# A change to a kernel

A Trainium2 kernel in raw Bass. Each change is traced through the code before it is run; then its result is given, and at the end why.

## The inputs

From the reference program:

~~~python
kernel_name = 'mk_conv_attn_hybrid_d4_conv_nhwc96_4543e3'
~~~

The reference program's inputs, by name, type and shape:

~~~text
x: float32 [4, 64, 64, 96]
L0_conv_in_proj_w: float32 [384, 96]
L0_conv_conv_w: float32 [192, 1, 3, 3]
L0_conv_conv_b: float32 [192]
L0_conv_x_proj_w: float32 [4, 38, 192]
L0_conv_dt_w: float32 [4, 192, 6]
L0_conv_dt_b: float32 [4, 192]
L0_conv_A_logs: float32 [768, 16]
L0_conv_Ds: float32 [768]
L0_conv_ln_w: float32 [192]
L0_conv_ln_b: float32 [192]
L0_conv_out_proj_w: float32 [96, 192]
L1_conv_in_proj_w: float32 [384, 96]
L1_conv_conv_w: float32 [192, 1, 3, 3]
L1_conv_conv_b: float32 [192]
L1_conv_x_proj_weight: float32 [4, 38, 192]
L1_conv_dt_projs_weight: float32 [4, 192, 6]
L1_conv_dt_projs_bias: float32 [4, 192]
L1_conv_A_logs: float32 [768, 16]
L1_conv_Ds: float32 [768]
L1_conv_ln_gamma: float32 [192]
L1_conv_ln_beta: float32 [192]
L1_conv_out_proj_w: float32 [96, 192]
L2_attn_Wqkv: float32 [96, 288]
L2_attn_bqkv: float32 [288]
L2_attn_Wff: float32 [96, 96]
L2_attn_bff: float32 [96]
L2_ffn_W1: float32 [384, 96]
L2_ffn_b1: float32 [384]
L2_ffn_W2: float32 [96, 384]
L2_ffn_b2: float32 [96]
L3_attn_Wqkv: float32 [96, 288]
L3_attn_bqkv: float32 [288]
L3_attn_Wff: float32 [96, 96]
L3_attn_bff: float32 [96]
L3_ffn_W1: float32 [384, 96]
L3_ffn_b1: float32 [384]
L3_ffn_W2: float32 [96, 384]
L3_ffn_b2: float32 [96]
~~~

## The kernel

This version passes the check below. Parts that the changes do not touch are left out, as marked.

~~~python
from contextlib import ExitStack
import concourse.bass as bass
from concourse import mybir
ALU = mybir.AluOpType
ACT = mybir.ActivationFunctionType
F32 = mybir.dt.float32
BF16 = mybir.dt.bfloat16
F16 = mybir.dt.float16
F8 = mybir.dt.float8e5
CH = 96
SIDE = 64
L = SIDE * SIDE
PAD = SIDE + 2
D = 2 * CH
NS = 16
RANK = 6
K = 4
TAPS = 9
HID = 4 * CH
HT = HID // 128
T = 1024
B = 512
NCH = L // T
STEPS = K * NCH
DB = 32
NQ = NS // 4
NG = 3
GT = 2 * NQ
NT = NG * GT
NP = NT // 2
TAIL = NCH - 1
RS, RH, RD, RP = 2, 3, 3, 4
C8 = L // B
ROWS = B // SIDE
XD = CH
XROWS = CH + RANK
YB, SLOT, PB, SB = 0, 1, 5, 6
# ... lines 38 to 44 stand in the diff
def windows(order):
    out = [[("pre", 0)]]
    for s in range(len(order) + 1):
        p, r = divmod(s, 4)
# ... lines 49 to 56 left out
        attn = [("attn", n) for n in layers]
        post = [("post", s - 1)] if s else []
# ... lines 59 to 78 stand in the diff
        self.saves, self.outs, self.loads = n["saves"], n["outs"], n["loads"]
        self.loaded, self.saved = loaded, saved
def jobs_of(order, plan):
    flat = [job for jobs in plan for job in jobs]
    done = {"pre": 0, "post": 0, "attn": 0, "saves": 0, "outs": 0, "loads": 0}
    out, held = {}, None
    for i, (kind, n) in enumerate(flat):
        follows = flat[i + 1] if i + 1 < len(flat) else None
        loaded = saved = False
        if kind == "pre":
            b, l = order[n]
            loaded = l == 0 or held != b
# ... lines 91 to 96 stand in the diff
            b, l = divmod(n, 2)
            loaded = held != b
            saved = l == 0 and follows != ("attn", n + 1)
# ... lines 100 to 143 left out
SUMS = (1, 3, 0, 2, K)
SUM_AT = (0, 2, 4, 8, 10)
# ... lines 146 to 151 stand in the diff
    nb = a["x"].shape[0]
    order = scan_order(nb)
    plan = windows(order)
    NSC = len(order)
    W = NSC * STEPS
# ... lines 157 to 161 left out
    x_d = dram("x_d", [nb, CH, L])
    t_d = dram("t_d", [nb, 2, CH, L])
    bc_d = dram("bc_d", [2, 2 * NS, T])
    ctx = ExitStack()
    with ctx:
        def sb(name, shape, dt=F32):
            return ctx.enter_context(nc.sbuf_tensor(name, shape, dt))
        def sem(name):
            return ctx.enter_context(nc.semaphore(name))
        def after(e, s, n):
            if n > 0:
# ... lines 173 to 181 stand in the diff
        dec = sb("dec", [128, RD, T])
        hs = sb("hs", [128, RH, T])
        pr = sb("pr", [128, RP, T])
        crep = sb("crep", [128, NQ, T])
# ... lines 186 to 192 stand in the diff
        wz = sb("wz", [CH, 2, D])
        cb = sb("cb", [CH, 2, 2])
        xp = sb("xp", [CH, 2, 2, K, XROWS])
# ... lines 196 to 227 left out
        g2 = sb("g2", [CH, 1])
        rstd = sb("rstd", [CH, 1])
# ... lines 230 to 247 stand in the diff
        selb_f = durf[0:CH, 384:896].rearrange("p (q n) -> p q n", q=NQ)
        neg_f = durf[0:CH, 896:1088].rearrange("p (v n) -> p v n", v=2)
        w1_f = durf[0:CH, 1088:1856].rearrange("p (l n) -> p l n", l=2)
        w2_f = durf[:, 1856:2432].rearrange("p (l m n) -> p l m n", l=2, m=HT)
# ... lines 252 to 255 left out
        ps = ctx.enter_context(nc.psum_tensor("ps", [128, 8, B], F32))
# ... lines 257 to 259 left out
        def lane(c, overlapped):
            return lanes[0 if overlapped else c % LANES]
        def through(m, c, overlapped):
# ... lines 263 to 275 stand in the diff
            return v.rearrange("p (r w) -> p r w", w=SIDE)
        w_in = sem("w_in")
# ... lines 278 to 280 left out
        xd_p, xd_a = sem("xd_p"), sem("xd_a")
        s_a, sub_p = sem("s_a"), sem("sub_p")
        z_p, z_a = sem("z_p"), sem("z_a")
        sp_a = sem("sp_a")
        du_g = sem("du_g")
        c_out = sem("c_out")
# ... lines 287 to 299 left out
        x_in = sem("x_in")
        st_v = sem("st_v")
        gn_v, gn_p, gn_a = sem("gn_v"), sem("gn_p"), sem("gn_a")
        nz_a = sem("nz_a")
        cu_p = sem("cu_p")
# ... lines 305 to 315 stand in the diff
        x_out = sem("x_out")
        ac_p, as_a, av_p, ar_a, at_v = sem("ac_p"), sem("as_a"), sem("av_p"), sem("ar_a"), sem("at_v")
# ... lines 318 to 324 left out
        o_out = sem("o_out")
        after_wait_p, after_wait_v, after_wait_a = sem("after_wait_p"), sem("after_wait_v"), sem("after_wait_a")
        before = jobs_of(order, plan)
# ... lines 328 to 352 left out
        def landed(m, c, one, of_lane, size, overlapped):
            return (one, size * (m + 1)) if overlapped else (of_lane[c % LANES], size * (c // LANES + 1))
# ... lines 355 to 359 left out
        def _(sp):
# ... lines 361 to 392 left out
            def load_x(done, src):
                after(sp, cu_p, C8 * UNITS * done.pre)
                after(sp, x_out, 16 * done.saves)
                after(sp, o_out, 16 * done.outs)
                sp.wait_ge(set_g, 1)
                sp.dma_start(xb[:, 1:1 + SIDE, 1:1 + SIDE], rows(src)).then_inc(x_in, 16)
# ... lines 399 to 411 left out
                            sp.dma_start(z_d[j].rearrange("(h p) t -> p h t", h=2)[:, :, cols], cst[:, 1]).then_inc(uz_out, 16)
                    yield
# ... lines 414 to 426 stand in the diff
                    if k == K:
                        src, dst = u_d[j][ch, B * c:B * (c + 1)], buf[:, h, :]
                    elif l == 0 and k % 2 == 1:
                        src = y_d[j, k][ch, :].rearrange("p (w r) -> p w r", r=SIDE)[:, :, ROWS * c:ROWS * (c + 1)]
                        dst = buf[:, h, :].rearrange("p (w r) -> p w r", r=ROWS)
                    else:
                        src, dst = y_d[j, k][ch, B * c:B * (c + 1)], buf[:, h, :]
                    sp.dma_start(dst, src).then_inc(arrived, 16)
            def post(j, overlapped):
                b, l = order[j]
                done = before["post", j]
                sp.wait_ge(y_out, 32 * NG * STEPS * (j + 1))
                after(sp, uz_out, 32 * C8 * done.pre)
                after(sp, fy_a, C8 * done.attn)
# ... lines 441 to 465 stand in the diff
                            arrived, _ = landed(m, c, zq_in, zqt_in, 32, overlapped)
                            for h in range(2):
                                sp.dma_start(lane(c, overlapped).zq[:, h, :], z_d[j][CH * h:CH * (h + 1), B * c:B * (c + 1)]).then_inc(arrived, 16)
                        if s == 38 and done.saved:
                            sp.wait_ge(px_v, m + 1)
                            sp.dma_start(rows(x_d[b])[:, ROWS * c:ROWS * (c + 1), :], chunk(c)).then_inc(x_out, 16)
                    yield
            def attn(N, overlapped):
# ... lines 474 to 480 left out
                for tick in range(a1_ticks(overlapped)):
                    for c in range(C8):
                        if overlapped and tick - a1_every(overlapped) * c == 6:
                            sp.wait_ge(at_v, M + c + 1)
                            sp.dma_start(t_d[b, l][:, B * c:B * (c + 1)], tnl[c % 2][0:CH, :]).then_inc(t_out[c % 2], 16)
# ... lines 486 to 491 left out
                for tick in range(A2_TICKS):
                    if overlapped and tick < C8:
                        after(sp, ao_p, M + tick - 1)
                        sp.wait_ge(kv_p, 2 * (M + C8))
                        sp.dma_start(tnl[tick % 2][0:CH, :], t_d[b, l][:, B * tick:B * (tick + 1)]).then_inc(t_in[tick % 2], 16)
                    yield
                for tick in range(ff_ticks(overlapped)):
                    for c in range(C8):
                        if tick - ff_every(overlapped) * c == 17 and (l == 1 or done.saved):
                            sp.wait_ge(fx_g, M + c + 1)
                            to, landed = (out[b], o_out) if l else (x_d[b], x_out)
                            sp.dma_start(rows(to)[:, ROWS * c:ROWS * (c + 1), :], chunk(c)).then_inc(landed, 16)
                    yield
            stages = {"pre": pre, "post": post, "attn": attn}
            def load_u(w):
                s, k, c = w // STEPS, w % STEPS // NCH, w % NCH
                l = order[s][1]
                need = 2 * (c + 1) if k == 0 else C8
                for h in range(2):
                    after(sp, ga_a, 2 * (w - 1) + h + 1)
                    sp.wait_ge(uz_out, 32 * (C8 * s + need))
                    ch = slice(CH * h, CH * (h + 1))
                    t0 = image_block(l, k, c, T)
                    if l == 0 and k % 2 == 1:
                        src = rows(u_d[s][ch, :])[:, :, t0 // SIDE:(t0 + T) // SIDE]
                        dst = ust[:, h, :].rearrange("p (h w) -> p h w", h=SIDE)
# ... lines 518 to 533 stand in the diff
                after(sp, exp_a, GT * (G - 1))
                after(sp, scan_v, GT * (G - 1))
                for j in range(2):
# ... lines 537 to 539 left out
                    sp.dma_start(dtr[:, 2 * (G % 2) + j, :], src.unsqueeze(1).to_broadcast([DB, 4, T])).then_inc(dt_in[G % 2], 16)
                for j in range(2):
                    h, jj = divmod(2 * g + j, NG)
                    sp.wait_ge(du_g, 2 * w + h + 1)
                    src = us[DB * jj:DB * (jj + 1), half(h, w), :]
                    sp.dma_start(dur[:, 2 * (G % 2) + j, :], src.unsqueeze(1).to_broadcast([DB, 4, T])).then_inc(du_in[G % 2], 16)
            def store_y(g, w):
# ... lines 547 to 549 left out
                for hf in range(2):
                    t0 = image_block(order[s][1], k, 2 * c + hf, B)
                    sp.dma_start(y_d[s, k][2 * DB * g:2 * DB * (g + 1), t0:t0 + B],
# ... lines 553 to 559 stand in the diff
            for w in range(W):
                if w % STEPS == 0:
                    side = beside(plan[w // STEPS + 1], stages, True)
                if w % STEPS == STEPS - 1:
                    run(side)
                for i in range(NT):
                    if i == 0:
                        load_group(1, w)
                    if i == 1:
                        load_b(w)
                        load_c(NQ - 1, w)
                        if w + 1 < W and (w == 0 or (w + 1) % STEPS == 0):
                            load_u(w + 1)
                    if i == 6 and w + 2 < W and (w + 2) % STEPS:
                        load_u(w + 2)
                    if i == 4 and w:
                        store_y(2, w - 1)
                    if i == 8:
                        load_group(2, w)
                    if i == 12:
                        store_y(0, w)
# ... lines 581 to 588 stand in the diff
                            load_c((i - 19) // 2, w + 1)
                    next(side, None)
# ... lines 591 to 593 left out
            sp.wait_ge(o_out, 16 * C8 * nb)
        @block.tensor
        def _(pe):
# ... lines 597 to 602 left out
            def pre(j, overlapped):
# ... lines 604 to 608 left out
                for tick in range(PRE_GN):
                    if tick == 6:
                        pe.wait_ge(gn_v, 4 * done.pre + 1)
                        pe.matmul(ps[0:CH, SB, 0:1], grp[:, :], mv[:, 0:1], start=True, stop=True).then_inc(gn_p, 1)
                    if tick == 8:
                        pe.wait_ge(gn_v, 4 * done.pre + 3)
                        pe.matmul(ps[0:CH, SB + 1, 0:1], grp[:, :], g2[:, :], start=True, stop=True).then_inc(gn_p, 1)
# ... lines 616 to 639 left out
            def post(j, overlapped):
# ... lines 641 to 643 left out
                if not overlapped:
                    pe.wait_ge(scan_v, W * NT)
                for tick in range(post_ticks(overlapped)):
                    for c in range(C8):
                        s = tick - post_every(overlapped) * c
                        m = C8 * done.post + c
# ... lines 650 to 657 stand in the diff
                            for h in range(2):
                                v = buf[:, h, :]
# ... lines 660 to 663 left out
                            mm.then_inc(sm_p, 1)
                        if s == 15:
                            if overlapped:
                                pe.wait_ge(ys_a, m + 1)
                            else:
                                pe.wait_ge(yt_v, c + 1)
# ... lines 670 to 679 left out
                        if s == 35:
                            pe.wait_ge(pg_g, m + 1)
# ... lines 682 to 685 left out
            def attn(N, overlapped):
# ... lines 687 to 747 left out
                for tick in range(ff_ticks(overlapped)):
                    for c in range(C8):
# ... lines 750 to 759 left out
                        if s in (6, 7, 8):
# ... lines 761 to 763 left out
                            if r == 2:
                                pe.wait_ge(f1_a, HT * m + 1)
# ... lines 766 to 768 left out
                        if s == 12:
                            pe.wait_ge(fc_a, m + 1)
                            pe.wait_ge(f1_a, HT * m + 2)
# ... lines 772 to 778 left out
            def x_dbl(hf, w):
                s, k = w // STEPS, w % STEPS // NCH
                l = order[s][1]
                pe.wait_ge(ga_a, 2 * w + 2)
                after(pe, z_a, 4 * w + 2 * hf)
                for h in range(2):
                    mm = pe.matmul(ps[0:XROWS, PB, :], xp[:, l, h, k, :], us[:, half(h, w), B * hf:B * (hf + 1)],
                                   start=(h == 0), stop=(h == 1))
                mm.then_inc(xd_p, 1)
            def residue(r, hf, w):
                pe.wait_ge(s_a, 6 * w + 3 * hf + r + 1)
                pe.matmul(ps[0:CH, PB, :], neg[:, r, :], sbc[:, w % 2, B * hf:B * (hf + 1)],
                          start=False, stop=True, skip_group_check=True).then_inc(sub_p, 1)
            def steps(h, hf, w):
                s, k = w // STEPS, w % STEPS // NCH
                if h == 0:
                    pe.wait_ge(s_a, 6 * w + 3 * hf + 3)
# ... lines 796 to 802 stand in the diff
                if i == 0:
                    pe.wait_ge(s_a, 6 * w + 6)
# ... lines 805 to 809 left out
            def reduce2(m):
# ... lines 811 to 815 left out
                for hf in range(2):
                    for j in range(2):
                        strip = 2 * hf + j
# ... lines 819 to 824 stand in the diff
                    residue(0, hf, w)
                    residue(1, hf, w)
                    steps(0, hf, w)
                    steps(1, hf, w)
# ... lines 829 to 834 stand in the diff
                if w % STEPS == STEPS - 1:
                    run(side)
                for i in range(NT):
                    n = w * NT + i
                    if n + 1 < W * NT and not on_pool(n + 1):
                        fill(n + 1)
# ... lines 841 to 854 stand in the diff
            run(beside(plan[NSC + 1], stages, False))
        @block.scalar
        def _(act):
# ... lines 858 to 861 left out
            def pre(j, overlapped):
                b, l = order[j]
                done = before["pre", j]
                N = done.pre
                for _ in range(x_lead(done, overlapped)):
                    yield
                for tick in range(PRE_GN):
                    if tick == 9:
                        act.wait_ge(gn_p, 2 * N + 2)
                        act.activation(rstd[:, :], ps[0:CH, SB + 1, 0:1], ACT.Ln, bias=eps[:, :]).then_inc(gn_a, 1)
                        act.wait_ge(gn_a, 2 * N + 1)
                        act.activation(rstd[:, :], rstd[:, :], ACT.Exp, scale=-0.5).then_inc(gn_a, 1)
                    if 11 <= tick < 15:
                        act.wait_ge(gn_v, 4 * N + 4)
                        if l == 1:
                            act.wait_ge(x_out, 16 * done.saves)
                        for c in (2 * (tick - 11), 2 * (tick - 11) + 1):
                            act.activation(chunk(c), chunk(c), ACT.Identity, scale=rstd[:, :], bias=nbias[:, :]).then_inc(nz_a, 1)
                    yield
                for tick in range(conv_ticks(overlapped)):
                    for c in range(C8):
                        n = C8 * N + c
                        for v in range(UNITS):
                            if tick == unit_tick(c, v, overlapped) + 1:
# ... lines 886 to 891 left out
                                else:
                                    act.activation(cst[:, 1, v // 2, :], ps[0:CH, SB, :], ACT.Identity).then_inc(ev_a, 1)
# ... lines 894 to 900 left out
            def post(j, overlapped):
                b, l = order[j]
                N = before["post", j].post
# ... lines 904 to 929 left out
            def attn(N, overlapped):
# ... lines 931 to 935 left out
                for tick in range(a1_ticks(overlapped)):
                    for c in range(C8):
# ... lines 938 to 950 left out
                        if s in (7, 8):
# ... lines 952 to 954 left out
                            act.activation(v.kvs[:, 2 * r:2 * r + 2, :], ps[:, v.bank + r, 0:2 * D].rearrange("p (t n) -> p t n", n=D),
                                           ACT.Identity).then_inc(kv_a, 1)
# ... lines 957 to 959 left out
                for tick in range(ff_ticks(overlapped)):
                    for c in range(C8):
# ... lines 962 to 974 left out
                        if s in (7, 8, 9):
                            r = s - 7
                            act.wait_ge(f1_p, HT * m + r + 1)
                            act.activation(v.h16[:, r, :], ps[:, v.bank + r % 2, :], ACT.Identity).then_inc(f1_a, 1)
                        if s == 10:
                            for r in range(HT):
                                act.wait_ge(f1_a, HT * m + r + 1)
                                act.activation(v.h16[:, r, :], v.h16[:, r, :], ACT.Relu, bias=b1q[:, l, r:r + 1]).then_inc(fh_a, 1)
                            act.wait_ge(fh_a, HT * (m + 1))
                            after(act, f2_p, through(m, c, overlapped))
                            act.sem_inc(after_wait_a, 1)
                            act.activation(v.hq, v.h16, ACT.Identity, saturate=False).then_inc(fc_a, 1)
                        if s == 13:
                            act.wait_ge(f2_p, m + 1)
                            after(act, fx_g, through(m, c, overlapped))
                            act.activation(v.y16, ps[0:CH, v.bank + 1, :], ACT.Identity).then_inc(fy_a, 1)
                            act.wait_ge(fy_a, m + 1)
                            act.activation(v.y16, v.y16, ACT.Identity, bias=b2q[:, l:l + 1]).then_inc(fb_a, 1)
                    yield
            stages = {"pre": pre, "post": post, "attn": attn}
# ... lines 995 to 1001 stand in the diff
                    ins = act.activation(dst, src, ACT.Identity)
# ... lines 1003 to 1011 stand in the diff
                else:
                    after(act, fill_p, others(NT * (w - 1)))
# ... lines 1014 to 1023 stand in the diff
                act.sem_inc(after_wait_a, 1)
                act.preload_act_table(ACT.Softplus)
                act.wait_ge(z_a, 4 * w + 4)
                for h in range(2):
                    v = de[:, half(h, w), :]
                    act.activation(v, v, ACT.Softplus, bias=dtb[:, order[s][1], k, h:h + 1]).then_inc(sp_a, 1)
                act.preload_act_table_set("natural_log_exp_and_others")
            def decay(n):
                w, i = divmod(n, NT)
                s, k = w // STEPS, w % STEPS // NCH
                G = n // GT
                if i % GT == 0:
                    act.wait_ge(dt_in[G % 2], 32 * (G // 2 + 1))
# ... lines 1037 to 1043 left out
                act.activation(to, dtr[:, 2 * (G % 2) + i % 2, :], ACT.Exp,
                               scale=ac[:, order[s][1], k, i:i + 1]).then_inc(exp_a, 1)
            def keep(n):
                w, i = divmod(n, NT)
                if w % NCH < TAIL:
                    act.wait_ge(scan_v, n + 1)
                    act.activation(carry[:, i:i + 1], hs[:, n % RH, T - 1:T], ACT.Identity).then_inc(carry_a, 1)
            def collect(E):
                w, g = divmod(E, NG)
                s, k = w // STEPS, w % STEPS // NCH
                act.wait_ge(red_p, NP * w + NQ * (g + 1))
                after(act, y_out, 32 * E)
# ... lines 1056 to 1061 stand in the diff
                for hf in range(2):
                    states_in(hf, w)
                    for r in range(3):
                        split(r, hf, w)
                    keep_z(0, hf, w)
                    keep_z(1, hf, w)
# ... lines 1068 to 1073 stand in the diff
                if w % STEPS == 0:
                    side = beside(plan[w // STEPS + 1], stages, True)
                if w % STEPS == STEPS - 1:
                    run(side)
                for i in range(NT):
# ... lines 1079 to 1085 left out
                    if i == 3 and w:
                        collect(NG * w - 1)
# ... lines 1088 to 1105 stand in the diff
        @block.vector
        def _(dve):
# ... lines 1108 to 1117 left out
            dve.tensor_tensor(dsum[:, :, :], ds_k[:, :, 0, :], ds_k[:, :, 1, :], ALU.add).then_inc(set_v, 1)
            for k in range(2, K):
                dve.wait_ge(set_v, k - 1)
                dve.tensor_tensor(dsum[:, :, :], dsum[:, :, :], ds_k[:, :, k, :], ALU.add).then_inc(set_v, 1)
# ... lines 1122 to 1131 left out
            dve.memset(sd[CH:CH + 1, 2048:3072], 1.0).then_inc(set_v, 1)
            def pre(j, overlapped):
                b, l = order[j]
                done = before["pre", j]
                N = done.pre
                for _ in range(x_lead(done, overlapped)):
                    yield
                for tick in range(PRE_GN):
                    if 1 <= tick < 5:
                        if done.loaded:
                            dve.wait_ge(x_in, 16 * (done.loads + 1))
                        else:
                            dve.wait_ge(px_v, C8 * done.post)
# ... lines 1145 to 1151 left out
                    if tick == 7:
                        dve.wait_ge(gn_p, 2 * N + 1)
                        dve.wait_ge(gn_v, 4 * N + 1)
                        dve.tensor_tensor(gd[:, :], mv[:, 0:1], ps[0:CH, SB, 0:1], ALU.subtract).then_inc(gn_v, 1)
                        dve.wait_ge(gn_v, 4 * N + 2)
                        dve.scalar_tensor_tensor(g2[:, :], gd[:, :], gd[:, 0:1], mv[:, 1:2], ALU.mult, ALU.add).then_inc(gn_v, 1)
# ... lines 1158 to 1164 left out
            def post(j, overlapped):
                N = before["post", j].post
                for tick in range(post_ticks(overlapped)):
                    for c in range(C8):
                        s = tick - post_every(overlapped) * c
                        m = C8 * N + c
                        v = lane(c, overlapped)
# ... lines 1172 to 1178 stand in the diff
                            dve.tensor_tensor(buf[2], buf[2], buf[3], ALU.add).then_inc(ya_v, 1)
                            dve.wait_ge(ya_v, 3 * c + 2)
# ... lines 1181 to 1186 left out
                            dve.tensor_tensor(v.ys, buf[0], buf[4], ALU.add).then_inc(yt_v, 1)
                        if s == 24:
                            dve.wait_ge(pr_a, 2 * m + 2)
                            dve.wait_ge(xc_a, m + 1)
                            for h in range(2):
                                ins = dve.tensor_tensor(v.ys[:, h, :], v.ys[:, h, :], ps[0:CH, v.bank, :], ALU.mult)
# ... lines 1193 to 1200 stand in the diff
                done = before["attn", N]
                M = C8 * N
                for _ in range(x_lead(done, overlapped)):
                    yield
                if not overlapped and l == 0:
                    dve.wait_ge(exp_a, W * NT)
                    dve.memset(dtr[CH:CH + 1, :, :], 1.0)
                for tick in range(a1_ticks(overlapped)):
                    for c in range(C8):
# ... lines 1210 to 1219 left out
                        if s == 11:
                            dve.wait_ge(am_p, m + 1)
                            if c == 0:
                                after(dve, mid_v, 3 * N)
                                dve.tensor_copy(macc, ps[0:CH, v.bank + 1, 0:CH]).then_inc(am_v, 1)
                            else:
                                dve.wait_ge(am_v, m)
                                dve.tensor_tensor(macc, macc, ps[0:CH, v.bank + 1, 0:CH], ALU.add).then_inc(am_v, 1)
                    yield
                dve.wait_ge(am_v, M + C8)
                dve.tensor_tensor(tbd, macc, mask[:, :], ALU.mult).then_inc(mid_v, 1)
                yield
                dve.wait_ge(mid_p, 2 * N + 1)
                dve.tensor_copy(mm_, ps[0:CH, SB, 0:CH]).then_inc(mid_v, 1)
                yield
                dve.wait_ge(mid_p, 2 * N + 2)
                dve.tensor_copy(pp, ps[0:CH + 1, SB + 1, 0:CH]).then_inc(mid_v, 1)
# ... lines 1237 to 1257 left out
            def inp(n):
                i, G = n % NT, n // GT
# ... lines 1260 to 1263 left out
            def states(n):
# ... lines 1265 to 1269 left out
                if on_pool(n):
                    G = n // GT
# ... lines 1272 to 1292 left out
        def _(pool):
# ... lines 1294 to 1300 left out
            def post(j, overlapped):
                N = before["post", j].post
# ... lines 1303 to 1311 left out
            def attn(N, overlapped):
# ... lines 1313 to 1339 left out
            def input_on_pool(n):
                w, G, j = n // NT, n // GT, n % 2
# ... lines 1342 to 1430 left out
~~~

## The check

Each version is built for the chip and then run in the instruction-level simulator with its race detector on. The run must end, and the outputs must be finite and agree with the reference within bounds. A version can fail by a data race, a semaphore race, a deadlock, NaN or inf, wrong values, a read of memory that it has not written, or a refusal by the build. The simulator fills memory that was never written with NaN and refuses most reads of bytes that still belong to an earlier tile.

## Change 1, to the kernel above

~~~diff
--- before.py
+++ after.py
@@ -38,7 +38,6 @@
 UNITS = 4
 MM = 2 * TAPS + 2
 UEND = (TAPS - 1, TAPS, 2 * TAPS, 2 * TAPS + 1)
-RK = 3
 def scan_order(nb):
     assert nb % 2 == 0
     return [(b, l) for p in range(0, nb, 2) for l in range(2) for b in (p, p + 1)]
@@ -59,20 +58,18 @@
         out.append(post + (pre + attn if r in (1, 2) and s < len(order) else attn + pre))
     return out
 class Lane:
-    def __init__(self, bank, sums, rest, attn):
+    def __init__(self, bank, gate, attn, at):
         half = "p (h t) -> p h t"
         self.bank = bank
-        self.yk = [sums[0:CH, 2 * B * r:2 * B * (r + 1)].rearrange(half, h=2) for r in range(RK)]
-        self.zq = rest[0:CH, 0:1024].rearrange(half, h=2)
-        self.ys = rest[0:CH, 1024:2048].rearrange(half, h=2)
-        self.xch = rest[0:CH, 2048:2560]
+        self.zq = gate[0:CH, 0:1024].rearrange(half, h=2)
+        self.ys = gate[0:CH, 1024:2048].rearrange(half, h=2)
         self.xa = attn[0:CH, 0:B]
         self.sq = attn[0:CH, B:2 * B]
         self.kvs = attn[:, 1024:1792].rearrange("p (t n) -> p t n", n=D)
-        self.xq = attn[0:CH, 3072:3200].bitcast(F8)
-        self.h16 = attn[:, 3200:3968].bitcast(F16).rearrange("p (m t) -> p m t", m=HT)
-        self.hq = attn[:, 1792:2176].bitcast(F8).rearrange("p (m t) -> p m t", m=HT)
-        self.y16 = attn[0:CH, 2176:2432].bitcast(F16)
+        self.h16 = attn[:, 1024:1792].bitcast(F16).rearrange("p (m t) -> p m t", m=HT)
+        self.hq = attn[:, at:at + 384].bitcast(F8).rearrange("p (m t) -> p m t", m=HT)
+        self.xq = attn[0:CH, at + 384:at + 512].bitcast(F8)
+        self.y16 = attn[0:CH, at + 512:at + 768].bitcast(F16)
 class Job:
     def __init__(self, n, loaded, saved):
         self.pre, self.post, self.attn = n["pre"], n["post"], n["attn"]
@@ -91,6 +88,7 @@
             held = None
         elif kind == "post":
             b, l = order[n]
+            loaded = True
             saved = l == 0 or follows != ("attn", 2 * b)
             held = b
         else:
@@ -146,6 +144,8 @@
 A1_EVERY, A2_EVERY, FF_EVERY = 9, 1, 12
 LANES = 3
 POST_LANES, A1_LANES, FF_LANES = 13, 4, 6
+def prep_places(w):
+    return (8, 11, 2, 21) if w % STEPS == 0 else (-10, -6, 4, 14)
 def conv_rate(overlapped):
     return 1 if overlapped else 4
 def build_program(nc, a, out):
@@ -173,9 +173,9 @@
                 e.wait_ge(s, n)
         xb = sb("xb", [CH, PAD, PAD])
         ust = sb("ust", [CH, 2, T])
-        us = sb("us", [CH, 3, T])
-        de = sb("de", [CH, 3, T])
-        xdf = sb("xdf", [XROWS, T])
+        us = sb("us", [CH, 4, T])
+        de = sb("de", [CH, 4, T])
+        xdf = sb("xdf", [XROWS, B])
         sbc = sb("sbc", [CH, 2, T], BF16)
         dtr = sb("dtr", [128, 4, T])
         dur = sb("dur", [128, 4, T])
@@ -186,7 +186,7 @@
         yst = sb("yst", [128, B])
         brep = sb("brep", [128, T])
         carry = sb("carry", [128, NT])
-        sd = sb("sd", [128, 5632])
+        sd = sb("sd", [128, 4096])
         tapw = sb("tapw", [XROWS, 2 * TAPS * D])
         tap = tapw[0:CH, :].rearrange("p (l t d) -> p l t d", l=2, t=TAPS)
         dtw = tapw[XD:XROWS, 0:2 * K * D].rearrange("p (l k d) -> p l k d", l=2, k=K)
@@ -230,18 +230,18 @@
         nbias = sb("nbias", [CH, 1])
         def flat(v):
             return v[:, :, :].rearrange("p r t -> p (r t)")
-        lanes = [Lane(SB, sd[:, 0:3072], sd[:, 3072:5632], sd),
-                 Lane(SLOT, flat(hs), flat(pr), flat(pr)),
-                 Lane(SLOT + 2, flat(dec), flat(crep), flat(crep))]
-        lanes[0].hq = sd[:, 3968:4352].bitcast(F8).rearrange("p (m t) -> p m t", m=HT)
-        lanes[0].y16 = sd[0:CH, 4352:4608].bitcast(F16)
+        lanes = [Lane(SB, sd[:, 2048:4096], sd, 3072),
+                 Lane(SLOT, flat(pr), flat(pr), 2048),
+                 Lane(SLOT + 2, flat(crep), flat(crep), 2048)]
+        yk = [sd[0:CH, 1024 * r:1024 * (r + 1)].rearrange("p (h t) -> p h t", h=2) for r in range(3)]
+        ykt = [v[0:CH, r, :].rearrange("p (h t) -> p h t", h=2) for v in (hs, dec, us) for r in range(3)]
         cst = sd[0:CH, 0:2048].rearrange("p (v h t) -> p v h t", v=2, h=2)
         tnl = [sd[0:CH + 1, 2048 + B * r:2048 + B * (r + 1)] for r in range(2)]
         tnt = [dtr[0:CH + 1, c // 2, B * (c % 2):B * (c % 2 + 1)] for c in range(C8)]
-        macc = sd[0:CH, 4608:4704]
-        tbd = sd[0:CH, 4704:4800]
-        mm_ = sd[0:CH, 4800:4896]
-        pp = sd[0:CH + 1, 4896:4992]
+        macc = sd[0:CH, 1792:1888]
+        tbd = sd[0:CH, 1888:1984]
+        mm_ = sd[0:CH, 3840:3936]
+        pp = sd[0:CH + 1, 3936:4032]
         convb = dtr[0:CH, :, :].rearrange("p r t -> p (r t)")[:, 0:2 * TAPS * D].rearrange("p (l t d) -> p l t d", l=2, t=TAPS)
         durf = dur[:, :, :].rearrange("p r t -> p (r t)")
         wx = durf[0:CH, 0:2 * D].rearrange("p (l d) -> p l d", l=2)
@@ -263,13 +263,15 @@
             return m - min(c, 0 if overlapped else LANES - 1)
         def tn(c, overlapped):
             return tnl[c % 2] if overlapped else tnt[c]
-        def sum_buffer(e, e0, overlapped):
+        def sum_buffer(m, n, overlapped):
             if overlapped:
-                return lanes[0].yk[e % RK], yk_in[e % RK], 32 * (e // RK + 1)
-            n, r = divmod(e - e0, RK * LANES)
-            return lanes[r // RK].yk[r % RK], ykt_in[r], 32 * (n + 1)
+                i = n % 5
+                r = i % 3
+                return yk[r], yk_in[r], 32 * (m + 1 if r == 2 else 2 * m + i // 3 + 1)
+            t, r = divmod(n, len(ykt))
+            return ykt[r], ykt_in[r], 32 * (t + 1)
         def half(h, w):
-            return 0 if h == 0 else 1 + w % 2
+            return 2 * (w % 2) + h
         def chunk(c):
             return xb[:, 1 + ROWS * c:1 + ROWS * (c + 1), 1:1 + SIDE]
         def rows(v):
@@ -305,11 +307,11 @@
         ev_a = sem("ev_a")
         silu_a = sem("silu_a")
         uz_out = sem("uz_out")
-        yk_in = [sem(f"yk_in{r}") for r in range(RK)]
+        yk_in = [sem(f"yk_in{r}") for r in range(3)]
         ya_v, yt_v = sem("ya_v"), sem("yt_v")
-        ykt_in = [sem(f"ykt_in{r}") for r in range(RK * LANES)]
-        xch_in, zq_in = sem("xch_in"), sem("zq_in")
-        xcht_in, zqt_in = [sem(f"xcht_in{r}") for r in range(LANES)], [sem(f"zqt_in{r}") for r in range(LANES)]
+        ykt_in = [sem(f"ykt_in{r}") for r in range(3 * LANES)]
+        zq_in = sem("zq_in")
+        zqt_in = [sem(f"zqt_in{r}") for r in range(LANES)]
         sm_p, ys_a, ct_p, xc_a = sem("sm_p"), sem("ys_a"), sem("ct_p"), sem("xc_a")
         pv_p, pr_a, pt_v, pf_a, pg_g, pj_p, px_v = (sem("pv_p"), sem("pr_a"), sem("pt_v"), sem("pf_a"),
                                                    sem("pg_g"), sem("pj_p"), sem("px_v"))
@@ -414,13 +416,14 @@
             def post_load(j, n, overlapped):
                 l = order[j][1]
                 c, i = divmod(n, 5)
-                e0 = 5 * C8 * before["post", j].post
-                e = e0 + n
-                if overlapped:
-                    after(sp, sm_p, e - RK + 1)
+                m = C8 * before["post", j].post + c
+                if not overlapped:
+                    after(sp, yt_v, (n - len(ykt)) // 5 + 1)
+                elif i == 2:
+                    after(sp, pg_g, m)
                 else:
-                    after(sp, yt_v, (n - RK * LANES) // 5 + 1)
-                buf, arrived, _ = sum_buffer(e, e0, overlapped)
+                    after(sp, sm_p, 5 * m + (-1, 0, 0, 1, 2)[i])
+                buf, arrived, _ = sum_buffer(m, n, overlapped)
                 for h in range(2):
                     ch = slice(CH * h, CH * (h + 1))
                     k = SUMS[i]
@@ -441,25 +444,19 @@
                 if not overlapped:
                     sp.wait_ge(scan_v, W * NT)
                     sp.wait_ge(red_p, W * NP)
-                for n in range(RK if overlapped else RK * LANES):
+                for n in range(3 if overlapped else len(ykt)):
                     post_load(j, n, overlapped)
-                x = a["x"][b] if l == 0 else x_d[b]
+                load_x(done, a["x"][b] if l == 0 else x_d[b])
                 for tick in range(post_ticks(overlapped)):
                     for c in range(C8):
                         s = tick - post_every(overlapped) * c
                         m = C8 * done.post + c
-                        if s == 2:
-                            after(sp, px_v, through(m, c, overlapped))
-                            after(sp, x_out, 16 * done.saves)
-                            after(sp, o_out, 16 * done.outs)
-                            arrived, _ = landed(m, c, xch_in, xcht_in, 16, overlapped)
-                            sp.dma_start(lane(c, overlapped).xch, x[:, B * c:B * (c + 1)]).then_inc(arrived, 16)
                         if overlapped and s in (3, 5):
-                            post_load(j, 5 * c + RK + (s - 3) // 2, True)
-                        if overlapped and s in (12, 14, 16) and c + 1 < C8:
-                            post_load(j, 5 * (c + 1) + (s - 12) // 2, True)
+                            post_load(j, 5 * c + 3 + (s - 3) // 2, True)
+                        if overlapped and s in (12, 14, 31) and c + 1 < C8:
+                            post_load(j, 5 * (c + 1) + (12, 14, 31).index(s), True)
                         if not overlapped and s == 12:
-                            for n in range(5 * c + RK * LANES, min(5 * (c + 1) + RK * LANES, 5 * C8)):
+                            for n in range(5 * c + len(ykt), min(5 * (c + 1) + len(ykt), 5 * C8)):
                                 post_load(j, n, False)
                         if s == 22:
                             sp.wait_ge(pv_p, m + 1)
@@ -518,16 +515,16 @@
                     else:
                         src, dst = u_d[s][ch, t0:t0 + T], ust[:, h, :]
                     sp.dma_start(dst, src).then_inc(ust_in[h], 16)
-            def store_c(w):
-                sp.wait_ge(xd_a, 2 * w + 2)
-                sp.dma_start(bc_d[w % 2], xdf[0:2 * NS, :]).then_inc(c_out, 16)
+            def store_c(hf, w):
+                sp.wait_ge(xd_a, 2 * w + hf + 1)
+                sp.dma_start(bc_d[w % 2, :, B * hf:B * (hf + 1)], xdf[0:2 * NS, :]).then_inc(c_out, 16)
             def load_c(q, w):
                 after(sp, prod_g, NT * (w - 1) + 2 * GT + 2 * q + 2)
-                sp.wait_ge(c_out, 16 * (w + 1))
+                sp.wait_ge(c_out, 32 * (w + 1))
                 sp.dma_start(crep[:, q, :], bc_d[w % 2, NS + 4 * q:NS + 4 * q + 4, :].partition_broadcast(DB)).then_inc(crep_in[q], 16)
             def load_b(w):
                 after(sp, bup_g, 2 * NG * w)
-                sp.wait_ge(c_out, 16 * (w + 1))
+                sp.wait_ge(c_out, 32 * (w + 1))
                 sp.dma_start(brep[:, :], bc_d[w % 2, NS - 4:NS, :].partition_broadcast(DB)).then_inc(brep_in, 16)
             def load_group(g, w):
                 G = NG * w + g
@@ -553,7 +550,8 @@
                                  yst[64 * hf:64 * (hf + 1), :]).then_inc(y_out, 16)
             run(beside(plan[0], stages, False))
             load_u(0)
-            store_c(0)
+            store_c(0, 0)
+            store_c(1, 0)
             for q in range(NQ - 1):
                 load_c(q, 0)
             load_group(0, 0)
@@ -581,8 +579,10 @@
                     if i == 20:
                         store_y(1, w)
                     if w + 1 < W:
-                        if i == 13:
-                            store_c(w + 1)
+                        if i == (8 if (w + 1) % STEPS == 0 else 0):
+                            store_c(0, w + 1)
+                        if i == (13 if (w + 1) % STEPS == 0 else 10):
+                            store_c(1, w + 1)
                         if i == 18:
                             load_group(0, w + 1)
                         if i in (19, 21, 23):
@@ -650,8 +650,8 @@
                         bank = lane(c, overlapped).bank
                         if overlapped and s in SUM_AT:
                             i = SUM_AT.index(s)
-                            k, e = SUMS[i], 5 * m + i
-                            buf, arrived, n = sum_buffer(e, 5 * C8 * done.post, overlapped)
+                            k = SUMS[i]
+                            buf, arrived, n = sum_buffer(m, 5 * c + i, overlapped)
                             pe.wait_ge(arrived, n)
                             if i == 0:
                                 after(pe, px_v, through(m, c, overlapped))
@@ -796,7 +796,7 @@
                     pe.wait_ge(xd_a, 2 * w + hf + 1)
                 else:
                     pe.wait_ge(z_a, 4 * w + 2 * hf + 1)
-                pe.matmul(ps[0:CH, PB, :], dtw[:, order[s][1], k, h * CH:(h + 1) * CH], xdf[XD:XROWS, B * hf:B * (hf + 1)],
+                pe.matmul(ps[0:CH, PB, :], dtw[:, order[s][1], k, h * CH:(h + 1) * CH], xdf[XD:XROWS, :],
                           start=True, stop=True, tile_position=(XD, 0)).then_inc(z_p, 1)
             def fill(n):
                 w, i = divmod(n, NT)
@@ -819,6 +819,18 @@
                         mm = pe.matmul(ps[32 * strip:32 * strip + 32, YB, :], red[:, :],
                                        pr[:, (2 * m + j) % RP, B * hf:B * (hf + 1)], start=(q == 0), stop=(q == NQ - 1))
                 mm.then_inc(red_p, 1)
+            def prepare_at(place, w):
+                if w < W:
+                    _, first, apart, second = prep_places(w)
+                    for hf, at in ((0, first), (1, second)):
+                        if place == at:
+                            x_dbl(hf, w)
+                        for r in range(2):
+                            if place == at + (1 + r) * apart:
+                                residue(r, hf, w)
+                        for h in range(2):
+                            if place == at + (3 + h) * apart:
+                                steps(h, hf, w)
             def prepare(w):
                 for hf in range(2):
                     x_dbl(hf, w)
@@ -829,6 +841,8 @@
             run(beside(plan[0], stages, False))
             prepare(0)
             fill(0)
+            for place in range(-10, 0):
+                prepare_at(place, 1)
             for w in range(W):
                 if w % STEPS == 0:
                     side = beside(plan[w // STEPS + 1], stages, True)
@@ -841,14 +855,8 @@
                     if i % 2 == 0 and n >= 4:
                         reduce2((n - 4) // 2)
                     for tick in (2 * i, 2 * i + 1):
-                        if w + 1 < W:
-                            for hf, t0 in ((0, 11), (1, 21)):
-                                if tick == t0:
-                                    x_dbl(hf, w + 1)
-                                if tick in (t0 + 2, t0 + 4):
-                                    residue((tick - t0) // 2 - 1, hf, w + 1)
-                                if tick in (t0 + 6, t0 + 8):
-                                    steps((tick - t0) // 2 - 3, hf, w + 1)
+                        prepare_at(tick, w + 1)
+                        prepare_at(tick - 2 * NT, w + 2)
                         next(side, None)
             for m in range(W * NP - 2, W * NP):
                 reduce2(m)
@@ -995,7 +1003,7 @@
             def gather(h, w):
                 s, k = w // STEPS, w % STEPS // NCH
                 act.wait_ge(ust_in[h], 16 * (w + 1))
-                G = NG * (w - 1) + 1 if h == 0 else NG * (w - 2) + 2
+                G = NG * (w - 2) + 1 + h
                 if G > 0:
                     act.wait_ge(du_in[G % 2], 32 * (G // 2 + 1))
                 for dst, src in to_scan(order[s][1], k, us[:, half(h, w), :], ust[:, h, :]):
@@ -1003,9 +1011,9 @@
                 ins.then_inc(ga_a, 1)
             def states_in(hf, w):
                 act.wait_ge(xd_p, 2 * w + hf + 1)
-                after(act, c_out, 16 * w)
-                after(act, z_p, 4 * w)
-                act.activation(xdf[:, B * hf:B * (hf + 1)], ps[0:XROWS, PB, :], ACT.Identity).then_inc(xd_a, 1)
+                after(act, c_out, 32 * w + 16 * hf)
+                after(act, z_p, 4 * w + 2 * hf)
+                act.activation(xdf[:, :], ps[0:XROWS, PB, :], ACT.Identity).then_inc(xd_a, 1)
             def split(r, hf, w):
                 if r:
                     act.wait_ge(sub_p, 4 * w + 2 * hf + r)
@@ -1014,10 +1022,10 @@
                 act.activation(sbc[:, w % 2, B * hf:B * (hf + 1)], ps[0:CH, PB, :], ACT.Identity).then_inc(s_a, 1)
             def keep_z(h, hf, w):
                 act.wait_ge(z_p, 4 * w + 2 * hf + h + 1)
-                G = NG * (w - 1) + 1 if h == 0 else NG * (w - 2) + 2
+                G = NG * (w - 2) + 1 + h
                 if G > 0:
                     act.wait_ge(dt_in[G % 2], 32 * (G // 2 + 1))
-                    act.wait_ge(du_g, 2 * (w - 1) + 1 if h == 0 else 2 * (w - 2) + 2)
+                    act.wait_ge(du_g, 2 * (w - 2) + h + 1)
                 act.activation(de[:, half(h, w), B * hf:B * (hf + 1)], ps[0:CH, PB, :], ACT.Identity).then_inc(z_a, 1)
             def softplus(w):
                 s, k = w // STEPS, w % STEPS // NCH
@@ -1056,6 +1064,23 @@
                 for dst, src in to_image(order[s][1], k, yst[:, :], ps[:, YB, :]):
                     ins = act.activation(dst, src, ACT.Identity)
                 ins.then_inc(ye_a, 1)
+            def prepare_at(place, w):
+                if w < W:
+                    gathers, first, apart, second = prep_places(w)
+                    late = apart // 2
+                    if place in (gathers, gathers + 1):
+                        gather(place - gathers, w)
+                    for hf, at in ((0, first + late), (1, second + late)):
+                        if place == at:
+                            states_in(hf, w)
+                        for r in range(3):
+                            if place == at + r * apart:
+                                split(r, hf, w)
+                        for h in range(2):
+                            if place == at + (3 + h) * apart:
+                                keep_z(h, hf, w)
+                    if place == 33:
+                        softplus(w)
             def prepare(w):
                 gather(0, w)
                 gather(1, w)
@@ -1068,6 +1093,8 @@
                 softplus(w)
             run(beside(plan[0], stages, False))
             prepare(0)
+            for place in range(-10, 0):
+                prepare_at(place, 1)
             decay(0)
             decay(1)
             for w in range(W):
@@ -1088,18 +1115,8 @@
                     if i in (11, 19):
                         collect(NG * w + (i - 11) // 8)
                     for tick in (2 * i, 2 * i + 1):
-                        if w + 1 < W:
-                            if tick in (8, 9):
-                                gather(tick - 8, w + 1)
-                            for hf, t0 in ((0, 12), (1, 22)):
-                                if tick == t0:
-                                    states_in(hf, w + 1)
-                                if tick in (t0, t0 + 2, t0 + 4):
-                                    split((tick - t0) // 2, hf, w + 1)
-                                if tick in (t0 + 6, t0 + 8):
-                                    keep_z((tick - t0) // 2 - 3, hf, w + 1)
-                            if tick == 33:
-                                softplus(w + 1)
+                        prepare_at(tick, w + 1)
+                        prepare_at(tick - 2 * NT, w + 2)
                         next(side, None)
             collect(NG * W - 1)
             run(beside(plan[NSC + 1], stages, False))
@@ -1172,7 +1189,7 @@
                         if not overlapped and s == 11:
                             buf = []
                             for n in range(5):
-                                b, arrived, count = sum_buffer(5 * m + n, 5 * C8 * N, overlapped)
+                                b, arrived, count = sum_buffer(m, 5 * c + n, overlapped)
                                 dve.wait_ge(arrived, count)
                                 buf.append(b)
                             dve.tensor_tensor(buf[0], buf[0], buf[1], ALU.add).then_inc(ya_v, 1)
@@ -1193,8 +1210,8 @@
                             ins.then_inc(pt_v, 1)
                         if s == 37:
                             dve.wait_ge(pj_p, m + 1)
-                            dve.wait_ge(*landed(m, c, xch_in, xcht_in, 16, overlapped))
-                            dve.tensor_tensor(chunk(c), rows(v.xch), rows(ps[0:CH, v.bank + 1, :]), ALU.add).then_inc(px_v, 1)
+                            dve.wait_ge(x_in, 16 * (before["post", j].loads + 1))
+                            dve.tensor_tensor(chunk(c), chunk(c), rows(ps[0:CH, v.bank + 1, :]), ALU.add).then_inc(px_v, 1)
                     yield
             def attn(N, overlapped):
                 l = N % 2
~~~

### Trace

1. Hunks in order.
 - Constants: RK goes.
 - `Lane`: yk and xch go; hq, xq, y16 and h16 move.
 - `jobs_of`: post jobs get `loaded = True`.
 - `prep_places(w)` is new: (8, 11, 2, 21) when w % STEPS == 0, else (-10, -6, 4, 14).
 - SBUF: us and de go from 3 to 4 slots, xdf from T to B columns, sd from 5632 to 4096.
 - Lanes, yk, ykt, macc, tbd, mm_ and pp are re-placed.
 - `sum_buffer` takes (m, n); `half` becomes 2 * (w % 2) + h.
 - Semaphores: xch_in and xcht_in go.
 - SP: `post_load` waits change, `load_x` replaces the xch loads, `store_c` is split by half, c_out counts 32 per w, and store_c moves to i = 0/10 or 8/13.
 - PE: the sum-buffer call changes, `steps` reads all of xdf, and `prepare_at` starts unit w in unit w-2, with a prologue for unit 1.
 - ACT: waits of gather, states_in and keep_z change; `prepare_at` and its prologue are added.
 - DVE: the sum-buffer call changes; the residual add is in place on chunk(c), waiting for x_in.

2. Space: sd loses 1536 columns (6144 bytes per partition), xdf loses 2048 bytes, us and de gain 4096 each. The net is 0, so the total equals that of the kernel that fitted.

3. Views. In sd, lane 0 has h16 and kvs both at 3072:3840 when its attn base is sd[2048:4096]? The constructor call is `Lane(SB, sd[:, 2048:4096], sd, 3072)`, so attn is sd itself: kvs/h16 1024:1792, hq 3072:3456, xq 3456:3584, y16 3584:3840, then mm_ 3840:3936 and pp 3936:4032. These end inside 4096; macc 1792:1888 and tbd 1888:1984 follow kvs. Only kvs and h16 share bytes, one in the first attention phase and one in the feed-forward phase. ykt draws r = 0..2 from hs (3 slots), dec (3) and us (4): nine entries, matching nine ykt_in. Index bounds hold.

4. us slots. Does gather(h, w) overwrite bytes still being read? Slot 2 * (w % 2) + h was last used by unit w-2. `divmod(2 * g + j, NG)` gives h=0 in groups 0 and 1, and h=1 in groups 1 and 2, so the last reader is G = 3(w-2)+1+h. That is the printed G, and `act.wait_ge(du_in[G % 2], 32 * (G // 2 + 1))` covers it. For w=2 this is G=1 and 2; for w=0 and 1 it is negative, with no earlier user. keep_z adds `du_g >= 2 * (w - 2) + h + 1` for de, the same unit and half.

5. xdf, now one half wide. states_in(1, w) waits c_out 32w+16 (store_c(0, w) landed) and z_p 4w+2 (both step matmuls of half 0). states_in(0, w+1) waits 32w+32 and 4w+4. Each store_c waits for xd_a from a states_in that already needed every earlier store landed, so c_out never has two stores in flight.

6. Bank PB. For an ordinary unit, PE places are x_dbl -6, residues -2 and 2, steps 6 and 10, then 14, 18, 22, 26 and 30. ACT has -4, 0, 4, 8, 12 and 16, 20, 24, 28, 32, softplus 33. The next unit's x_dbl is at tick 42 and waits z_a 4w, so the chains do not interleave. When the next unit is a multiple of 16, it starts at 11, still after the earlier one.

7. The prologue for unit 1. Is its input loaded in time? ACT runs `prepare(0)`, then `prepare_at(place, 1)` for -10..-1. At place -10, gather(0, 1) waits `ust_in[h], 16 * (w + 1)` = 32. The SP prologue issues only `load_u(0)`, giving 16. load_u(1) is issued in the loop, at w=0: `if i == 1:` ... `if w + 1 < W and (w == 0 or ...): load_u(w + 1)`. ACT therefore stands until SP reaches i = 1. That alone need not be fatal.

8. Does SP reach i = 1 of w = 0? At i = 0 SP does `load_group(1, 0)`: G=1, exp_a and scan_v thresholds are 0 and skipped, du_g needs only unit 0, whose softplus is in ACT's prepare(0). Then the new line `if i == (8 if (w + 1) % STEPS == 0 else 0): store_c(0, w + 1)` applies. STEPS = 4 * 4 = 16 and 1 % 16 is not 0, so the index is 0: SP runs store_c(0, 1) in iteration i = 0, before i = 1.

9. store_c(0, 1) waits `xd_a, 2 * w + hf + 1` = 3. prepare(0) gives xd_a two increments. The third comes from states_in(0, 1), at ACT place -4. That follows gather(0, 1) at -10, where ACT stands, and also needs xd_p = 3 from x_dbl(0, 1), which waits ga_a >= 4, both gathers of unit 1. Those need ust_in at 32, from load_u(1), which stands behind store_c(0, 1) on SP.

10. Could another line feed this? ust_in is incremented in load_u alone among the printed lines, and the SP lines from `run(beside(plan[0], ...))` through the i = 1 block are printed without a gap. The `i == 6` load is for w+2, later still. The old code had store_c(1) at i = 13, after load_u(1), so it had no such cycle. Cycle: SP at xd_a 3, ACT at ust_in[0] 32, PE at ga_a 4.

11. Later units: for w+1 = 17, load_u(17) is issued at w=15, i=6, and store_c(0, 17) at w=16, i=0. load_u(2) is issued at w=0, i=6, ahead of store_c(0, 2). Only unit 1 is inverted.

12. bc_d reuse: store_c(0, w+1) at i=0 overwrites the half that unit w-1 loaded. The loads of unit w-1 are consumed before store_y(0, w-1) can be issued if its wait follows ye_a; that wait is in a left-out line. It bears only on a later point than step 9.

13. The post stages with their in-place residual add and shared ykt buffers run after unit 0 in program order, so nothing there can come first. plan[0] is only the first pre stage, whose bytes (cst, sd 0:2048) did not move.

14. Weighing: the us, de, xdf and PB handovers close. The first-unit order on SP does not: store_c(0, 1) sits ahead of load_u(1), on which it depends through ACT and PE. That is certain on every schedule and is met right after the first preparation. A hang is the forecast.

Verdict before the run: it deadlocks (chance of passing: 3 in 100).

### Result

The version deadlocked.

~~~text
DeadlockException: Deadlock detected!
simulate(): machine quiescent with 7 timeline(s) still parked — deadlock:
  Core 0: ACT waits for SP, SP waits for ACT.
  Core 0: ACT is stuck at I-34549 (Activation, kernel.py:1010): ust_in0 (Sem104) is 16 and must be >= 32. SP I-167 (DMACopy, kernel.py:517) would add 16, but comes 4 instructions after I-160, where SP is stuck; 126 more instructions would add to it.
  Core 0: SP is stuck at I-160 (DMACopy, kernel.py:520): xd_a (Sem108) is 2 and must be >= 3. ACT I-34555 (Activation, kernel.py:1016) would add 1, but comes 3 instructions after I-34549, where ACT is stuck; 253 more instructions would add to it.
  Core 0: DVE is stuck at I-58184 (EventSemaphore, just before kernel.py:1294): exp_a (Sem126) is 0 and must be >= 1. ACT I-34558 (Activation, kernel.py:1052) would add 1, but comes 5 instructions after I-34549, where ACT is stuck; 3071 more instructions would add to it.
  Core 0: PE is stuck at I-10365 (EventSemaphore, just before kernel.py:785): ga_a (Sem106) is 2 and must be >= 4. ACT I-34549 (Activation, kernel.py:1010) would add 1, but ACT is stuck at it; 253 more instructions would add to it.
  Core 0: PL is stuck at I-80103 (EventSemaphore, just before kernel.py:1356): scan_v (Sem127) is 0 and must be >= 1. DVE I-58185 (TensorScalarPtr, kernel.py:1294) would add 1, but comes 1 instruction after I-58184, where DVE is stuck; 3071 more instructions would add to it.
~~~

## Trying a fix

Steps 8 to 10 found it: SP I-160 is store_c(0, 1), waiting for xd_a 3; ACT I-34549 is gather(0, 1), waiting for ust_in0 32 from I-167, in load_u(1). The repair must issue load_u(1) ahead of that store, in the SP prologue.

~~~diff
--- before.py
+++ after.py
@@ -551,4 +551,5 @@
             run(beside(plan[0], stages, False))
             load_u(0)
+            load_u(1)
             store_c(0, 0)
             store_c(1, 0)
@@ -567,5 +568,5 @@
                         load_b(w)
                         load_c(NQ - 1, w)
-                        if w + 1 < W and (w == 0 or (w + 1) % STEPS == 0):
+                        if w + 1 < W and (w + 1) % STEPS == 0:
                             load_u(w + 1)
                     if i == 6 and w + 2 < W and (w + 2) % STEPS:
~~~

load_u(1) waits only for the finished pre stage and for ga_a 1 and 2, which prepare(0) supplies first, so SP, ACT and PE can all leave their prologues. Each unit is still loaded once and the ust_in counts keep their order. No buffer grows. The remaining risk is a second fault in the moved post and attention buffers or in the early chains, whose waits are partly left out; the printed handovers close. Chance of passing: 77 in 100.

The patched version passed the check.

The pass confirms that with `load_u(1)` issued before the loop all queues run to the end and the moved buffers hold; it does not show the result on a chip, where the version was not run. The patch cures the fault and gives up none of the early preparation. "must issue load_u(1) ahead of that store, in the SP prologue" is too narrow: inside the loop at i = 0, ahead of `store_c(0, w + 1)`, would also do.

## Why change 1 failed

The rule comes from the code: a wait on an in-order queue must not need, through other queues, something issued later on that same queue. Before the change, `store_c(1)` came at i = 13, behind `load_u(1)` at i = 1, and ACT and PE prepared unit 1 only inside the loop.

A chip would hang too: the waits are real semaphore waits, and the Trainium skill's page on debugging hangs names unsatisfiable waits as a cause.

The trace in hindsight. The forecast was right, and steps 7 to 10 decided it.

Step 3 is false in "Only kvs and h16 share bytes". `yk[2]`, `zq` and the two `tnl` buffers all lie in sd 2048:3072, and `cst` (0:2048) also covers `macc` and `tbd`. Lane 0's `ys` (3072:4096) likewise covers `hq`, `xq`, `y16`, `mm_` and `pp`. The new `after(sp, pg_g, m)` for i == 2 appears to guard the reuse of sd 2048:3072 between `zq` and `yk[2]`; the lines that raise `pg_g` are left out, and the trace never examined this wait. This bears only on a later point than the hang.

Step 12 rested on a left-out wait of `store_y`. The failing run stops too early to settle it; the patched version keeps that store placement and passed with the race detector on.

To carry over. When a stage is prepared earlier, list for each queue its waits and what it issues in order, the prologue and first units included, and check that no wait on the new stage stands ahead of something on the same queue that the awaited increment needs, directly or through other queues.
